# A change to a kernel

A Trainium2 kernel in raw Bass. Each change is traced through the code before it is run; then its result is given, and at the end why.

## The inputs

The reference program's inputs, by name, type and shape:

~~~text
x: float32 [8, 256, 512]
ctx_2048: float32 [8, 256, 512]
g_xattn: float32 [2]
g_ffn: float32 [2]
L0_xattn_w: float32 [512]
L0_xattn_u: float32 [512]
L0_ffn_W1: float32 [2048, 512]
L0_ffn_W2: float32 [512, 2048]
L0_ffn_W3: float32 [2048, 512]
L1_xattn_time_decay: float32 [512]
L1_xattn_time_first: float32 [512]
L1_ffn_gate_w: float32 [8, 512]
L1_ffn_w1: float32 [8, 1024, 512]
L1_ffn_w2: float32 [8, 512, 1024]
L1_ffn_w3: float32 [8, 1024, 512]
~~~

## The kernel

This version passes the check below. Parts that the changes do not touch are left out, as marked.

~~~python
import collections
import itertools
from contextlib import ExitStack
import concourse.bass as bass
from concourse import mybir
F32 = mybir.dt.float32
F16 = mybir.dt.float16
I32 = mybir.dt.int32
ALU = mybir.AluOpType
ACT = mybir.ActivationFunctionType
AX = mybir.AxisListType.X
P = 128
BATCH, T, D = 8, 256, 512
TOK = BATCH * T
NT = 512
NG = TOK // NT
NB = NT // T
C = D // P
W = C * NT
H = 2048
J = H // P
E, I = 8, 1024
IC = I // P
TILES = NT // P
EPS = 1e-5
JITTER2 = 0.02
SW = 256.0
# ... lines 28 to 35 stand in the diff
LIST = E * TOK + SPARE + AHEAD * P
EXPERT = 2 * C * I + IC * D
U = NT
EU = EXPERT // U
UP_PIECES = C * I // U
NU = E * EU
RING = 4
QUEUES = 2
ADD, SUB, MUL, MAXO = ALU.add, ALU.subtract, ALU.mult, ALU.max
# ... lines 45 to 49 left out
STEPS = [("stats", 0, 0), ("r0", 0, 3), ("newton", 1, 0), ("norm", 1, 2), ("kT0", 2, 1), ("e0", 2, 2), ("k0", 2, 3),
         ("kT1", 3, 1), ("e1", 3, 2), ("k1", 3, 3), ("ln", 4, 1), ("den", 4, 2), ("rec", 4, 3), ("num", 5, 2), ("mix", 6, 2),
         ("yT0", 8, 0), ("add0", 8, 0), ("yT1", 8, 1), ("add1", 9, 0), ("r2", 9, 2), ("newton2", 9, 2), ("norm2", 10, 1),
         ("xh", 10, 3)]
TAIL = {"pre": [("xl", 11, 0)],
        "post": [("xT0", 11, 0), ("kt0", 11, 0), ("xl", 11, 0), ("xT1", 11, 1), ("kt1", 11, 2), ("last", 12, 0), ("raw", 12, 0)]}
EARLY = {"stats": (1, 0), "r0": (1, 1), "newton": (1, 3), "norm": (1, 3)}
# ... lines 57 to 62 stand in the diff
            ("h", 1), "yT1", "add1", "r2", "newton2", ("w", 1), "norm2", ("h", 2), "xT0", "xh0", "xl0", "xT1", "xh1",
            "xl1", ("h", 3)]
QORDER = [u for k, u in (x for x in PROLOGUE if isinstance(x, tuple)) if k == "q"]
LATE = {1: 2, 2: 3, 3: 4, 5: 5, 6: 6, 7: 7}
EPILOGUE = [("post", NG - 1, s) for s, _, _ in STEPS + TAIL["post"]] + [("post", NG - 1, s) for s, _ in GATE_STEPS]
# ... lines 68 to 73 left out
def steps_beside(g, j, place):
    n, found = J * g + j, []
    for kind, gb in BRANCHES:
        if (kind, gb) in FIRST:
            steps = [(s,) + EARLY.get(s, (d, at)) if (kind, gb) == ("pre", 1) else (s, d, at) for s, d, at in STEPS + TAIL[kind]]
# ... lines 79 to 84 stand in the diff
    return list(range(first, first + UNITS[g][j]))
LEND, LENT, GIVEN = max(LATE), 26, 30
MORE = 2
def unit_places():
    done = list(itertools.accumulate(n for row in UNITS for n in row))
    last = [-1] * RING + [done[LEND] - 1] * MORE + [done[GIVEN] - 1] * MORE
    uses, places = [0] * (RING + 2 * MORE), []
    for u in range(NU):
# ... lines 93 to 96 left out
        places.append((k, uses[k], last[k]))
        uses[k], last[k] = uses[k] + 1, u
    return places
PLACES = unit_places()
# ... lines 101 to 107 stand in the diff
            order += steps_beside(g, j, 0) + steps_beside(g, j, 1)
# ... lines 109 to 115 stand in the diff
            return ctx.enter_context(nc.sbuf_tensor(name, shape, dt))
        def sem(name):
            return ctx.enter_context(nc.semaphore(name))
        xn_rows = nc.dram_tensor("xn_rows", (TOK + P, 2 * D), F16).ap()
        e16 = nc.dram_tensor("e16", (NU * P, 2 * U), F16).ap()
        row_list = nc.dram_tensor("row_list", (LIST, 2), I32).ap()
        weights = sb("weights", [P, 2 * EXPERT], F32)
        w16 = weights[:, :].bitcast(F16)
        wj = w16.rearrange("p (j w s n) -> p j w s n", j=J, w=3, s=2)
        X = sb("X", [P, NG, TILES, D], F32)
        V = sb("V", [P, W], F32)
        A1 = sb("A1", [P, W], F32)
        E1 = sb("E1", [P, W], F32)
# ... lines 129 to 131 left out
        raw = sb("raw", [P, RING, U], F32)
        halves = sb("halves", [P, RING, 2, U], F16)
        hs = sb("hs", [P, 2, 2, NT], F16)
# ... lines 135 to 144 left out
        ones1 = sb("ones1", [P, P], F16)
        gw = sb("gw", [P, C, E], F32)
        entry = sb("entry", [P, 2, TOK // P, 2], I32)
        ebs = sb("ebs", [P, E], F32)
        dsc = sb("dsc", [P, E], F32)
        blk = sb("blk", [P, 16], F32)
# ... lines 151 to 155 left out
        r4 = [sb(f"r4_{n}", [P, TILES], F32) for n in range(4)]
        a16 = sb("a16", [P, 2, TILES, E], F16)
        cum = sb("cum", [P, E], F32)
        pos = sb("pos", [P, 2, TOK // P], I32)
        cnt = sb("cnt", [P, 6, E], F32)
# ... lines 161 to 170 stand in the diff
        HBANKS = [2, 3, 4, 5, 0, 1]
        side = PS[:, S0:S0 + 2, :].rearrange("p b n -> p (b n)")
        names = """const_in hot_in idn_in gains_th dec_ready eu_ready zeroed
            w_hi w_lo q_bf q_hi q_lo had_out had_hi had_lo spare_in
            v_in stats_done r0_done newton_done norm_done side_full e1_done scan_done den_done ln_done rec_done
            y_done y2_done add_done xh_done xl_done kt_done raw_done xrh_done xrl_done
# ... lines 177 to 182 stand in the diff
        xs_in = [sem(f"xs_in{n}") for n in range(2)]
        w_in = [sem(f"w_in{n}") for n in range(2)]
        q_in = [sem(f"q_in{n}") for n in range(4)]
        wl = [sem(f"expert_in{n}") for n in range(QUEUES)]
        unit_in = [sem(f"unit_in{n}") for n in range(RING + 2 * MORE)]
        unit_out = [sem(f"unit_out{n}") for n in range(RING + 2 * MORE)]
        idx_s = [sem(f"idx_in{n}") for n in range(AHEAD)]
        row_s = [sem(f"rows_in{n}") for n in range(AHEAD)]
        rowT = [sem(f"rows_turned{n}") for n in range(TURNS)]
# ... lines 192 to 199 stand in the diff
        later = lambda t, c: seq(t, c)[:, :, 1:T]
        before = lambda t, c: seq(t, c)[:, :, 0:T - 1]
        half = lambda t, a: t[:, :].rearrange("p (c a t) -> p c a t", c=C, t=T)[:, :, a, :]
        xr = SQ[:, :].bitcast(F16).rearrange("p (i s d) -> p i s d", i=TILES, s=2)
        flat = lambda t: t.rearrange("p r n -> p (r n)")
# ... lines 205 to 211 left out
        def q_dst(u, h):
            return wj[:, bass.ds(u, 4, 4), 2, h, :]
        four = lambda t: t.rearrange("p (j d) -> p j d", d=D)
        raws = [raw[:, k, :] for k in range(RING)] + [X[:, g, i, :] for g in (3, 0) for i in range(MORE)]
        pairs = ([halves[:, k, :, :] for k in range(RING)] +
# ... lines 217 to 223 stand in the diff
        xTf = [xsv[:, n * 2 * D:(n + 1) * 2 * D].rearrange("p (c n) -> p c n", n=P) for n in range(TURNS)]
        sil = [A1[:, 0:I], A1[:, I:2 * I]]
        aTb = [SQ[:, n * I:(n + 1) * I].bitcast(F16) for n in range(2)] + [xsv[:, (2 + n) * 2 * I:(3 + n) * 2 * I] for n in range(2)]
        aTt = [t.rearrange("p (c s n) -> p s c n", s=2, c=IC) for t in aTb]
        aTf = [t.rearrange("p (c n) -> p c n", n=P) for t in aTb]
        hid = [E1[:, n * I:(n + 1) * I].bitcast(F16).rearrange("p (c s n) -> p c s n", s=2, n=P) for n in range(2)]
# ... lines 230 to 235 stand in the diff
            sp.dma_start(gn[:, :], gains).then_inc(s["hot_in"], 16)
            sp.dma_start(xg(0), x_tm[0, :, :]).then_inc(x_in[0], 16)
            sp.dma_start(idn[:, :], ident).then_inc(s["idn_in"], 16)
            def load_q(u):
                sp.dma_start(qstage[u], w2t[:, 4 * u:4 * u + 4, :].rearrange("p j d -> p (j d)")).then_inc(q_in[u], 16)
# ... lines 241 to 244 left out
            sp.dma_start(V[:, :], ctx_cm[0, :, :]).then_inc(s["v_in"], 16)
            sp.dma_start(wstage[0], w13[0, :, :]).then_inc(w_in[0], 16)
            for t, a in CONSTS:
                sp.dma_start(t, a).then_inc(s["const_in"], 16)
# ... lines 249 to 279 left out
            for u in range(NU):
                if u in due:
                    to_channels(due[u])
                sp.wait_ge(s["unit_lo"], u + 1)
                sp.dma_start(e16[u * P:(u + 1) * P, :].rearrange("p (s n) -> p s n", s=2), pairs[PLACES[u][0]]).then_inc(unit_out[PLACES[u][0]], 16)
                load_units(u)
                if u == lent:
                    for k in range(RING, RING + MORE):
                        sp.wait_ge(unit_out[k], 16 * USES[k])
# ... lines 289 to 301 stand in the diff
                for c in range(pieces):
                    if e >= 2 and c == UP_PIECES:
# ... lines 304 to 310 stand in the diff
                gp.wait_ge(s["spare_in"], 48)
                gp.wait_ge(s["pos_done"], g + 1)
                gp.wait_ge(s["const_in"], 16 * len(CONSTS))
                for i in range(g * TILES, (g + 1) * TILES):
                    for k in range(2):
                        gp.indirect_dma_start(row_list, bass.IndirectOffsetOnAxis(ap=pos[:, k, i:i + 1], axis=0),
                                              entry[:, k, i, :], None).then_inc(s["scat_done"], 16)
            roots = [0]
            def root(kind, g, second):
                n = 2 * branch_index(kind, g) + second
                gp.wait_ge(s["stats_done"], 2 * n + 2)
                gp.wait_ge(s["newton_done"], n)
                roots[0] += 1
                gp.tensor_scalar(rt[:, 0, :], mv[:, :, 1], EPS, None, ADD).then_inc(s["gchain"], 1)
                gp.wait_ge(s["gchain"], roots[0])
                gp.tensor_tensor(rt[:, 0, :], rt[:, 0, :], eps[:, 1:2].to_broadcast([P, TILES]), ALU.pow).then_inc(s["r0_done"], 1)
            gp.wait_ge(s["zeroed"], 1)
            root("pre", 0, 0)
            root("pre", 0, 1)
            for g in range(NG):
                for j in range(J):
                    for place in range(4):
# ... lines 333 to 344 stand in the diff
            gp.wait_ge(s["x3_out"], 16 * NG)
            for k in range(RING + MORE, RING + 2 * MORE):
                gp.wait_ge(unit_out[k], 16 * USES[k])
            def first_row(i):
                return gp.value_load(table[0:1, 2, bass.ds(i, 1)], min_val=0, max_val=LIST - P)
            def load_list(i, n, k):
                gp.dma_start(idxt[:, k, :], row_list[bass.ds(first_row(i), P), :]).then_inc(idx_s[k], 16)
            def load_out_list(i, par):
                gp.dma_start(outl[:, par, :], row_list[bass.ds(first_row(i), P), :]).then_inc(out_s[par], 16)
            def gather(i, n, k):
                gp.wait_ge(idx_s[k], 16 * n)
                gp.sem_inc(s["gathers"], 1)
                gp.indirect_dma_start(grow[k], None, xn_rows, bass.IndirectOffsetOnAxis(ap=idxt[:, k, 0:1], axis=0)).then_inc(row_s[k], 16)
            def add_out(i, n, par, last=False):
                if not (isinstance(i, int) and i == 0):
                    gp.wait_ge(ysto[1 - par], 16 * (n - 1 + par))
                    gp.sem_inc(s["gathers"], 1)
                if not last:
                    load_out_list(i + 1, 1 - par)
                gp.wait_ge(s["y_ready"], i + 2)
                gp.sem_inc(s["gathers"], 1)
                gp.indirect_dma_start(out, bass.IndirectOffsetOnAxis(ap=outl[:, par, 0:1], axis=0), yt[par], None, compute_op=ADD).then_inc(ysto[par], 16)
            load_list(0, 1, 0)
            load_list(1, 1, 1)
            gather(0, 1, 0)
            for i in range(2, AHEAD):
# ... lines 371 to 376 stand in the diff
                        gp.wait_ge(rowT[(k - 1) % TURNS], 16 * (AHEAD // TURNS * (n - 1) + (k - 1) // TURNS + 1))
                    gather(i + AHEAD - 1, n + (k > 0), (k + AHEAD - 1) % AHEAD)
                    gp.wait_ge(row_s[k], 16 * n)
                    gp.sem_inc(s["gathers"], 1)
                    load_list(i + AHEAD, n + 1, k)
                add_out(i, (AHEAD // 2) * (n - 1) + k // 2 + 1, k % 2, last)
# ... lines 383 to 396 left out
        def _(act):
            chain = [0]
            def link(ins):
                chain[0] += 1
                ins.then_inc(s["achain"], 1)
                act.wait_ge(s["achain"], chain[0])
# ... lines 403 to 526 left out
            for item in PROLOGUE:
                if isinstance(item, str):
                    run("pre", 0, item)
                elif item[0] != "b":
                    {"w": w_high, "q": q_high, "h": had_high}[item[0]](item[1])
# ... lines 532 to 540 stand in the diff
                act.dma_start_transpose(xTf[k % TURNS], grow[k]).then_inc(rowT[k % TURNS], 16)
            def block(i, n, k):
                par = k % 2
                act.wait_ge(s["h1_done"], i + 1)
                act.wait_ge(s["act_done"], i + 1)
                act.activation(sil[0], h1, ACT.Silu, scale=1.0 / (SW * SX)).then_inc(s["sil_done"], 1)
                if not (isinstance(i, int) and i + TURNS - 1 >= SLOTS):
                    if not (isinstance(i, int) and i == 0):
                        act.wait_ge(s["up_done"], i + 1)
                    turn_rows(i + TURNS - 1, n + (k + TURNS - 1) // AHEAD + 1, (k + TURNS - 1) % AHEAD)
                act.wait_ge(s["act_done"], i + 2)
                if not (isinstance(i, int) and i < 2):
                    act.wait_ge(hidT[(k - 2) % TURNS], 16 * (AHEAD // TURNS * n + (k - 2) // TURNS + 1))
                act.activation(hid[par][:, :, 0, :], act8, ACT.Copy).then_inc(s["aT_used"], 1)
                act.wait_ge(s["aTl_done"], i + 1)
                if not (isinstance(i, int) and i < TURNS):
# ... lines 557 to 562 stand in the diff
            for k in range(AHEAD):
                block(k, 0, k)
            rounds = SLOTS // AHEAD
# ... lines 566 to 571 left out
        def _(ve):
            chain = [0]
            def link(ins):
                chain[0] += 1
                ins.then_inc(s["vchain"], 1)
                ve.wait_ge(s["vchain"], chain[0])
# ... lines 578 to 611 left out
            def run(kind, g, step):
# ... lines 613 to 672 left out
                elif step in ("gate1", "gate1b"):
# ... lines 674 to 677 left out
                    mx1, mx2, w_, sm = (t[:, :] for t in r4)
# ... lines 679 to 698 left out
                    ve.tensor_tensor(f, oh1, oh2, ADD).then_inc(s["d_done"], 1)
                    ve.wait_ge(s["d_done"], g + 1)
                    for i in range(TILES):
# ... lines 702 to 707 stand in the diff
                    ve.wait_ge(s["ex_done"], g + 1)
                    for k, (d, keep) in enumerate(((d1, keep1), (d2, keep2))):
                        link(ve.tensor_tensor(d, d, keep, MUL))
# ... lines 711 to 713 left out
                elif step == "ranked":
                    ve.wait_ge(s["side_full"], FILLS.index((kind, g, "rank")) + 1)
                    rk = side[:, 0:TILES * E].rearrange("p (i e) -> p i e", e=E)
                    wide_i = lambda t: t.rearrange("p (o e) -> p o e", o=1).to_broadcast([P, TILES, E])
                    _, oh1, oh2, _, _, _, _, _, f, tmp = (t[:, :, :] for t in q)
                    link(ve.tensor_tensor(f, rk, wide_i(ebs[:, :]), ADD))
                    for k, oh in enumerate((oh1, oh2)):
                        link(ve.tensor_tensor(tmp, oh, f, MUL))
                        link(ve.tensor_reduce(r4[3][:, :], tmp, AX, ADD))
                        ins = ve.tensor_copy(pos[:, k, g * TILES:(g + 1) * TILES], r4[3][:, :])
# ... lines 724 to 749 left out
                ve.scalar_tensor_tensor(pairs[PLACES[u][0]][:, 1, :], raws[PLACES[u][0]], SW, pairs[PLACES[u][0]][:, 0, :], MUL, SUB).then_inc(s["unit_lo"], 1)
# ... lines 751 to 757 left out
                ve.scalar_tensor_tensor(sg[:, n % 2, :], sg[:, n % 2, :], SH / (SW * SX), bank(BBANK), MUL, MUL).then_inc(s["hid_done"], 1)
# ... lines 759 to 772 left out
            def resid(g):
                ve.wait_ge(s["down_done"], J * (g + 1))
                o = PS[:, OUT0:OUT0 + TILES, :].rearrange("p b n -> p (b n)")
                ve.scalar_tensor_tensor(xg(g), o, sc[:, 2:3], xg(g), MUL, ADD).then_inc(s["resid_done"], 1)
                ve.wait_ge(s["resid_done"], g + 1)
            for item in PROLOGUE:
                if isinstance(item, str):
                    run("pre", 0, item)
                else:
                    {"b": butterflies, "w": w_low, "q": q_low, "h": had_low}[item[0]](item[1])
# ... lines 783 to 794 stand in the diff
            link(ve.memset(cnt[:, 3, :], 1.0))
            link(ve.tensor_tensor_scan(cnt[:, 2, :], cnt[:, 3, :], cnt[:, 1, :], 0.0, MUL, ADD))
            link(ve.tensor_scalar(cnt[:, 4, :], cnt[:, 2, :], 1.0, None, ADD))
            link(ve.tensor_copy(starts[:, :], cnt[:, 4, :]))
            sno3 = sno[:, :].rearrange("p (s o) -> p s o", o=1).to_broadcast([P, COLS, E])
# ... lines 800 to 810 stand in the diff
            link(ve.tensor_scalar(sl[:, 3, :], sl[:, 0, :], 16.0 * (EU // 2 // QUEUES), 16.0 * (UP_PIECES // QUEUES), MUL, ADD))
            link(ve.tensor_copy(table[:, 3, :], sl[:, 3, :]))
            link(ve.tensor_scalar(sl[:, 1, :], sl[:, 0, :], 1.0, None, ALU.is_equal))
            for e in range(3, E, 2):
# ... lines 815 to 821 stand in the diff
                if not (isinstance(i, int) and i == 0):
                    ve.wait_ge(s["aT_used"], i)
                    ve.wait_ge(s["aTl_done"], i)
                ve.scalar_tensor_tensor(sil[1], sil[0], SH / (SW * SX), h3, MUL, MUL).then_inc(s["act_done"], 1)
            def hidden_low(i, par):
                ve.wait_ge(s["aT_used"], i + 1)
                ve.tensor_tensor(hid[par][:, :, 1, :], act8, hid[par][:, :, 0, :], SUB).then_inc(s["aTl_done"], 1)
            def evac_y(i, n, par):
                ve.wait_ge(s["slot_down"], i + 2)
                ve.wait_ge(out_s[par], 16 * n)
                ve.tensor_scalar(yt[par], bank(6 + par), outl_w[:, par, 1:2], None, MUL).then_inc(s["y_ready"], 1)
            ve.memset(cnt[:, 5, 0:1], 0.0).then_inc(s["act_done"], 1)
            ve.memset(cnt[:, 5, 1:2], 0.0).then_inc(s["y_ready"], 1)
            def block(i, n, par):
                hidden(i)
                if not (isinstance(i, int) and i < 2):
                    if not (isinstance(i, int) and i < 4):
                        ve.wait_ge(ysto[par], 16 * (n - 1))
                    evac_y(i - 2, n, par)
# ... lines 841 to 850 stand in the diff
        @blockv.tensor
        def _(te):
            PAIRS = ((0, 0), (0, 1), (1, 0))
            def side_free(fill):
# ... lines 855 to 860 left out
                elif step in ("yT0", "yT1"):
                    te.wait_ge(s["add_done"], 2 * b + a + 1)
                elif step == "last":
# ... lines 864 to 869 stand in the diff
                    te.wait_ge(s["kt_done"], 2 * g + a + 1)
            def run(kind, g, step):
                if (kind, g, step) not in FILLS:
                    return
                b, fill, a = branch_index(kind, g), FILLS.index((kind, g, step)), 2 * int(step.endswith("1"))
                side_free(fill)
                if step in ("kT0", "kT1", "xT0", "xT1"):
                    te.wait_ge(s["idn_in"], 16)
                    te.wait_ge(s["norm_done"], 2 * b + (step[0] == "x") + 1)
                    for c in (a, a + 1):
                        for i in range(TILES):
                            ins = te.transpose(bank(S0 + c - a)[:, i * P:(i + 1) * P], A1[:, i * D + c * P:i * D + (c + 1) * P], idn[:, :])
                elif step in ("yT0", "yT1"):
                    te.wait_ge(s[("y_done", "y2_done")[a // 2]], b + 1)
                    for i in (a, a + 1):
                        for c in range(C):
                            ins = te.transpose(bank(S0 + i - a)[:, c * P:(c + 1) * P], ch(V, c)[:, i * P:(i + 1) * P], idn[:, :])
                elif step == "last":
                    te.wait_ge(s["kt_done"], 2 * g + 2)
                    te.wait_ge(s["const_in"], 16 * len(CONSTS))
# ... lines 890 to 895 stand in the diff
                        o = bank(S0)[:, i * E:(i + 1) * E]
                        te.matmul(o, tris[:, :], a16[:, 0, i, :], start=True, stop=False)
                        ins = te.matmul(o, ones1[:, :], a16[:, 1, i, :], start=False, stop=True)
                ins.then_inc(s["side_full"], 1)
            def up(g, j):
                n = J * g + j
                for bk, w, sem_, free in ((ABANK, 0, "a_done", "sil1_done"), (BBANK, 1, "b_done", "hid_done")):
                    if n:
                        te.wait_ge(s[free], n)
                    for k, (a, b) in enumerate(PAIRS):
                        for c in range(C):
                            ins = te.matmul(bank(bk), wj[:, j, w, a, c * P:(c + 1) * P], xs[:, g % 2, b, c, :],
                                            start=(k == 0 and c == 0), stop=(k == 2 and c == C - 1))
                    ins.then_inc(s[sem_], 1)
            def down(g, j):
# ... lines 911 to 914 left out
                for i in range(TILES):
                    for k, (a, b) in enumerate(PAIRS):
                        ins = te.matmul(bank(OUT0 + i), hs[:, n % 2, b, i * P:(i + 1) * P], wj[:, j, 2, a, :],
                                        start=j == 0 and k == 0, stop=j == J - 1 and k == 2)
                ins.then_inc(s["down_done"], 1)
            for item in PROLOGUE:
                if isinstance(item, str):
                    run("pre", 0, item)
                elif item[0] == "h":
# ... lines 924 to 927 left out
                    for a in range(4):
                        if 4 * b + a >= 6:
                            te.wait_ge(s["had_lo"], 4 * b + a - 5)
                        for n, (k, half) in enumerate((k, half) for k in range(4) for half in range(2)):
                            sign = bin(a & k).count("1") % 2
                            ins = te.matmul(bank(HBANKS[(4 * b + a) % 6]), hads[:, sign, :], wj[:, 4 * b + k, 2, half, :], start=(n == 0), stop=(n == 7))
                        ins.then_inc(s["had_out"], 1)
            te.wait_ge(s["had_lo"], 16)
            for g in range(NG):
                for j in range(J):
# ... lines 938 to 948 left out
                    for step in steps_beside(g, j, 1):
                        run(*step)
# ... lines 951 to 969 stand in the diff
                te.wait_ge(rowT[k], 16 * n)
                if not (isinstance(i, int) and i == 0):
                    te.wait_ge(s["sil_done"], i)
                for n in range(2 * I // NT):
                    if n == I // NT:
                        te.wait_ge(s["act_done"], i + 1)
                    for c in range(C):
                        for m, (b, a) in enumerate(ROWS_FIRST):
                            ins = te.matmul(bank(n), xTt[k][:, b, c, :], weights_of(off, 2 * I // NT * c + n, a),
                                            start=(c == 0 and m == 0), stop=(c == C - 1 and m == 2))
                    if n == I // NT - 1:
                        ins.then_inc(s["h1_done"], 1)
                ins.then_inc(s["up_done"], 1)
            def experts_down(i, n, k, loads, off, after=None):
# ... lines 984 to 988 left out
                for c in range(IC):
                    for m, (b, a) in enumerate(ROWS_FIRST):
                        ins = te.matmul(bank(6 + k % 2), aTt[k][:, b, c, :], weights_of(off, 2 * C * I // U + c, a),
# ... lines 992 to 997 left out
            def block(i, n, k, last=False):
                first, need = isinstance(i, int) and i < 2, []
                if not first:
                    need_down, off_down = load_need(i - 2), load_off(i - 2)
                if not last:
                    off_up = load_off(i + 1)
                if not first:
                    experts_down(i - 2, n + (k - 2) // TURNS, (k - 2) % TURNS, need_down, off_down,
                                 lambda: None if last else need.append(load_need(i + 1)))
                elif not last:
                    need.append(load_need(i + 1))
                if not last:
                    experts_up(i + 1, n + (k + 1) // TURNS, (k + 1) % TURNS, need[0], off_up)
# ... lines 1011 to 1021 left out
def kernel(**inputs):
# ... lines 1023 to 1037 left out
    lower = np.arange(P)
# ... lines 1039 to 1041 left out
    arrays = {
# ... lines 1043 to 1055 left out
        "ones16": np.ones((P, P), np.float16),
        "tok_id": np.stack([np.broadcast_to(lower[:, None] + P * np.arange(TOK // P), (2, P, TOK // P)).transpose(1, 0, 2),
                            np.zeros((P, 2, TOK // P), np.int64)], 3).astype(np.int32),
# ... lines 1059 to 1064 stand in the diff
    }
    arrays = {k: np.ascontiguousarray(v) for k, v in arrays.items()}
    nc = bacc.Bacc("TRN2", target_bir_lowering=False, num_devices=1)
# ... lines 1068 to 1072 left out
~~~

## The check

Each version is built for the chip and then run in the instruction-level simulator with its race detector on. The run must end, and the outputs must be finite and agree with the reference within bounds. A version can fail by a data race, a semaphore race, a deadlock, NaN or inf, wrong values, a read of memory that it has not written, or a refusal by the build. The simulator fills memory that was never written with NaN and refuses most reads of bytes that still belong to an earlier tile. The race detector takes semaphore waits and drains, with what follows from them, as order. Queue order serves between TensorE's matmuls and transposes, except in the row-tile case below; on another engine it does not order a compute instruction's write after an earlier compute instruction's read, whatever the distance. It also counts as data races, when nothing orders them, two engines on one PSUM bank and 32-partition quadrant, reads included; two matmuls from different row tiles of one tiling mode into one bank and quadrant; and two Pool instructions in which different Q7 cores both read or both write the same 16 partitions, the cores being counted from each operand's start partition. A wait on an engine's compute instruction covers its earlier compute instructions. Most reads of SBUF or PSUM bytes last written under another tensor's name are refused, padding included.

## Change 1, to the kernel above

~~~diff
--- before.py
+++ after.py
@@ -28,8 +28,9 @@
 SX = 64.0
 SH = 16.0
 U_TOP = 80.0
-SLOTS = 2 * TOK // P + E - 1
-SPARE = (SLOTS - 2 * TOK // P) * P
+FULL = 2 * (TOK - NT) // E // P
+SLOTS = 2 * TOK // P - FULL + E - 1
+SPARE = (E - 1) * P
 AHEAD = 8
 TURNS = 4
 COLS = SLOTS + AHEAD
@@ -57,6 +58,7 @@
 BRANCHES = [("pre", 0), ("pre", 1), ("pre", 2), ("post", 0), ("pre", 3), ("post", 1), ("post", 2), ("post", 3)]
 FIRST = {("pre", 1): -1, ("pre", 2): 9, ("post", 0): 19, ("pre", 3): 29, ("post", 1): 39, ("post", 2): 49}
 GATE_STEPS = [("gate1", 0), ("gate1b", 0), ("rank", 1), ("gate2", 0), ("ranked", 0)]
+CHOICE = [("total0", 63, 0), ("total", 63, 1), ("chosen", 63, 2)]
 GATES = {0: (31, 37, 38, 40, 40), 1: (51, 57, 58, 59, 59), 2: (61, 62, 62, 63, 63)}
 PROLOGUE = ["stats", "r0", "newton", "norm", ("b", 0), "kT0", "e0", "k0", "kT1", ("q", 0), "e1", "k1", ("b", 3), ("q", 3),
             ("b", 1), "den", "ln", ("q", 1), "rec", ("b", 2), ("q", 2), "num", ("w", 0), "mix", ("h", 0), "yT0", "add0",
@@ -79,6 +81,8 @@
             found += [(kind, gb, s) for s, d, at in steps if FIRST[kind, gb] + d == n and at == place]
         if kind == "post" and gb in GATES:
             found += [(kind, gb, s) for (s, p), at in zip(GATE_STEPS, GATES[gb]) if at == n and p == place]
+        if (kind, gb) == ("post", NG - 2):
+            found += [(kind, gb, s) for s, at, p in CHOICE if at == n and p == place]
     return found
 def chunk_units(g, j):
     first = sum(map(sum, UNITS[:g])) + sum(UNITS[g][:j])
@@ -101,7 +105,7 @@
 USES = collections.Counter(k for k, _, _ in PLACES)
 def bank_fills():
     def of(kind, step):
-        return step in ("kT0", "kT1", "yT0", "yT1", "xT0", "xT1", "rank", "last")
+        return step in ("kT0", "kT1", "yT0", "yT1", "xT0", "xT1", "rank", "last", "total")
     order = [("pre", 0, s) for s in PROLOGUE if isinstance(s, str)]
     for g in range(NG):
         for j in range(J):
@@ -109,7 +113,7 @@
     return [x for x in order + EPILOGUE if of(x[0], x[2])]
 FILLS = bank_fills()
 def build(nc, x_tm, ctx_cm, vecs, gains, w13, w2t, gate_t, ew, had, ident,
-          tri, ones16, tok_id, ebase, desc, blocks, slot_no, spare_rows, zero_rows, out):
+          tri, ones16, tok_id, ebase, desc, blocks, turn_of, slot_no, spare_rows, zero_rows, out):
     ctx = ExitStack()
     with ctx:
         def sb(name, shape, dt):
@@ -161,10 +165,17 @@
         cmp16 = sb("cmp16", [P, E, 16], F32)
         sl = sb("sl", [P, 4, COLS], F32)
         sle = E1[:, 0:COLS * E].rearrange("p (s e) -> p s e", e=E)
+        sle2 = E1[:, COLS * E:2 * COLS * E].rearrange("p (s e) -> p s e", e=E)
         table = sb("table", [P, 4, COLS], I32)
         idxt = sb("idxt", [P, AHEAD, 2], I32)
         outl = sb("outl", [P, 2, 2], I32)
         starts = sb("starts", [P, E], I32)
+        dmod = sb("dmod", [P, E, E], F32)
+        place_of = sb("place_of", [P, E, E], F32)
+        pick = sb("pick", [P, 5, E], F32)
+        cum16 = sb("cum16", [P, E], F16)
+        order = sb("order", [P, E + 1], I32)
+        idxf = sb("idxf", [P, FULL, 2], I32)
         PS = ctx.enter_context(nc.psum_tensor("PS", [P, 8, NT], F32))
         bank = lambda n: PS[:, n, :]
         ABANK, BBANK, OUT0, S0, S1 = 0, 1, 2, 6, 7
@@ -177,6 +188,7 @@
             a_done b_done sil1_done hid_done hh_done hl_done down_done resid_done
             x3_out xn_out d_done ex_done asg_done pos_done scat_done cum_done count_done table_done
             up_done act_done slot_down aT_used aTl_done unit_hi unit_lo h1_done turns
+            total_ready chosen full_h1 full_up full_sil full_act full_hi full_lo full_down full_y full_idx
             y_ready gathers sil_done vchain achain gchain""".split()
         s = {n: sem(n) for n in names}
         x_in = [sem(f"x_in{n}") for n in range(NG)]
@@ -192,8 +204,13 @@
         ysto = [sem(f"y_store{n}") for n in range(2)]
         out_s = [sem(f"out_in{n}") for n in range(2)]
         hidT = [sem(f"hidden_turned{n}") for n in range(TURNS)]
+        full_rows = [sem(f"full_rows{n}") for n in range(FULL)]
+        full_rowT = [sem(f"full_rows_turned{n}") for n in range(FULL)]
+        full_hidT = [sem(f"full_hidden_turned{n}") for n in range(FULL)]
+        full_sto = [sem(f"full_store{n}") for n in range(FULL)]
         entry_w = entry[:, :, :, :].bitcast(F32)
         outl_w = outl[:, :, :].bitcast(F32)
+        idxf_w = idxf[:, :, :].bitcast(F32)
         xg = lambda g: X[:, g, :, :].rearrange("p i d -> p (i d)")
         ch = lambda t, c, n=1: t[:, c * NT:(c + n) * NT]
         seq = lambda t, c: ch(t, c).rearrange("p (a t) -> p a t", t=T)
@@ -217,7 +234,7 @@
                  [X[:, g, MORE + i, :].bitcast(F16).rearrange("p (s n) -> p s n", s=2) for g in (3, 0) for i in range(MORE)])
         blockv = ctx.enter_context(nc.Block())
         CONSTS = [(hads[:, :, :], had), (tris[:, :], tri), (ones1[:, :], ones16),
-                  (entry[:, :, :, :], tok_id), (ebs[:, :], ebase), (dsc[:, :], desc), (blk[:, :], blocks),
+                  (entry[:, :, :, :], tok_id), (ebs[:, :], ebase), (dsc[:, :], desc), (blk[:, :], blocks), (dmod[:, :, :], turn_of),
                   (sno[:, :], slot_no), (gw[:, :, :], gate_t)]
         grow = [X[:, n // TILES, n % TILES, :].bitcast(F16) for n in range(AHEAD)]
         xsv = xs[:, :, :, :, :].rearrange("p g a c n -> p (g a c n)")
@@ -230,6 +247,12 @@
         hidf = [E1[:, n * I:(n + 1) * I].bitcast(F16) for n in range(2)]
         act8 = sil[1].rearrange("p (c n) -> p c n", n=P)
         yt = [V[:, n * D:(n + 1) * D] for n in range(2)]
+        full_row = [X[:, 2, n, :].bitcast(F16) for n in range(FULL)]
+        fsil = [flat(raw[:, 2 * n:2 * n + 2, :]) for n in range(2)]
+        fact8 = fsil[1].rearrange("p (c n) -> p c n", n=P)
+        fhidf = [halves[:, 2 * n:2 * n + 2, :, :].rearrange("p r s n -> p (r s n)") for n in range(2)]
+        fhid = [t.rearrange("p (c s n) -> p c s n", s=2, n=P) for t in fhidf]
+        fyt = [hs[:, n, :, :].rearrange("p s n -> p (s n)").bitcast(F32) for n in range(2)]
         @blockv.sync
         def _(sp):
             sp.dma_start(vec[:, :, :], vecs).then_inc(s["hot_in"], 16)
@@ -289,13 +312,16 @@
                     sp.dma_start(xg(3), x_tm[3, :, :]).then_inc(x_in[3], 16)
             for k in range(RING + 2 * MORE):
                 sp.wait_ge(unit_out[k], 16 * USES[k])
-            sp.wait_ge(s["down_done"], NG * J)
             pieces = EU // 2
             wreg = w16.rearrange("p (b c n) -> p b c n", b=2, c=pieces)
-            e16v = e16.rearrange("(e c u p) n -> e c p u n", e=E, c=pieces, u=2)
+            sp.wait_ge(s["chosen"], 1)
             for e in range(E):
+                if e < 2:
+                    sp.wait_ge(s["down_done"], NG * J - (J // 2 if e == 0 else 0))
                 if e == 2:
+                    sp.wait_ge(s["full_down"], FULL)
                     sp.wait_ge(s["table_done"], 1)
+                base = sp.value_load(order[0:1, e:e + 1], min_val=0, max_val=(E - 1) * EU * P)
                 if e >= 2:
                     first = sp.value_load(starts[0:1, e - 2:e - 1], min_val=1, max_val=SLOTS + 1)
                     sp.wait_ge(s["up_done"], first)
@@ -304,7 +330,13 @@
                         sp.wait_ge(s["slot_down"], first)
                     if e * pieces + c >= QUEUES:
                         sp.wait_ge(wl[c % QUEUES], 16 * ((e * pieces + c) // QUEUES))
-                    sp.dma_start(wreg[:, e % 2, c, :].rearrange("p (u n) -> p u n", u=2), e16v[e, c, :, :, :]).then_inc(wl[c % QUEUES], 16)
+                    sp.dma_start(wreg[:, e % 2, c, :].rearrange("p (u n) -> p u n", u=2),
+                                 e16[bass.ds(base + c * 2 * P, 2 * P), :].rearrange("(u p) n -> p u n", u=2)).then_inc(wl[c % QUEUES], 16)
+                if e == 0:
+                    sp.wait_ge(s["b_done"], J * (NG - 1))
+                    for a in range(FULL):
+                        sp.wait_ge(full_rows[a], 16)
+                        sp.dma_start_transpose(xTf[a], full_row[a]).then_inc(full_rowT[a], 16)
         @blockv.gpsimd
         def _(gp):
             def scatter(g):
@@ -333,12 +365,28 @@
                         for kind, gb, step in steps_beside(g, j, place):
                             if step in ("r0", "r2"):
                                 root(kind, gb, step == "r2")
-                            if step == "ranked" and gb < NG - 2:
+                            if step == "ranked":
                                 scatter(gb)
             root("post", NG - 1, 0)
-            scatter(NG - 2)
+            def full_add(a):
+                gp.wait_ge(s["full_y"], a + 1)
+                gp.sem_inc(s["gathers"], 1)
+                gp.indirect_dma_start(out, bass.IndirectOffsetOnAxis(ap=idxf[:, a, 0:1], axis=0), fyt[a % 2], None, compute_op=ADD).then_inc(full_sto[a], 16)
+            gp.wait_ge(s["chosen"], 1)
+            gp.wait_ge(s["scat_done"], 16 * 2 * (TOK - NT) // P)
+            gp.sem_inc(s["gathers"], 1)
+            most = gp.value_load(order[0:1, E:E + 1], min_val=0, max_val=(E - 1) * TOK)
+            gp.dma_start(idxf[:, :, :], row_list[bass.ds(most, FULL * P), :].rearrange("(a p) o -> p a o", p=P)).then_inc(s["full_idx"], 16)
+            gp.wait_ge(s["xn_out"], 32 * (NG - 1))
+            gp.wait_ge(s["x3_out"], 16 * (NG - 1))
+            gp.wait_ge(s["full_idx"], 16)
+            gp.sem_inc(s["gathers"], 1)
+            for a in range(FULL):
+                gp.indirect_dma_start(full_row[a], None, xn_rows[0:TOK - NT, :], bass.IndirectOffsetOnAxis(ap=idxf[:, a, 0:1], axis=0)).then_inc(full_rows[a], 16)
             root("post", NG - 1, 1)
             scatter(NG - 1)
+            for a in range(FULL - 1):
+                full_add(a)
             gp.wait_ge(s["table_done"], 1)
             gp.wait_ge(s["scat_done"], 16 * 2 * TOK // P)
             gp.wait_ge(s["xn_out"], 32 * NG)
@@ -371,6 +419,9 @@
                 load_list(i, 1, i)
                 gather(i - 1, 1, i - 1)
             load_out_list(0, 0)
+            full_add(FULL - 1)
+            for a in range(FULL):
+                gp.wait_ge(full_sto[a], 16)
             def block(i, n, k, last=False):
                 if not last:
                     if not (isinstance(i, int) and i == 0):
@@ -532,9 +583,42 @@
             for g in range(NG):
                 for j in range(J):
                     chunk(g, j)
-            for step in EPILOGUE:
-                run(*step)
             h1 = PS[:, 0:2, :].rearrange("p b n -> p (b n)")
+            def full_silu(a):
+                act.wait_ge(s["full_h1"], a + 1)
+                act.wait_ge(s["full_act"], a)
+                if a == 0:
+                    act.wait_ge(s["unit_lo"], NU)
+                act.activation(fsil[0], h1, ACT.Silu, scale=1.0 / (SW * SX)).then_inc(s["full_sil"], 1)
+            def full_high(a):
+                act.wait_ge(s["full_act"], a + 1)
+                if a == 0:
+                    for k in range(RING):
+                        act.wait_ge(unit_out[k], 16 * USES[k])
+                if a >= 2:
+                    act.wait_ge(full_hidT[a - 2], 16)
+                    act.wait_ge(s["full_down"], a - 1)
+                act.activation(fhid[a % 2][:, :, 0, :], fact8, ACT.Copy).then_inc(s["full_hi"], 1)
+                act.wait_ge(s["full_lo"], a + 1)
+                if a == 0:
+                    act.wait_ge(s["b_done"], NG * J)
+                    for n in range(FULL):
+                        act.wait_ge(full_rowT[n], 16)
+                act.sem_inc(s["turns"], 1)
+                act.dma_start_transpose(aTf[2 + a % 2], fhidf[a % 2]).then_inc(full_hidT[a], 16)
+            def last(*steps):
+                for step in steps:
+                    run("post", NG - 1, step)
+            last("r0", "norm", "e0", "e1", "ln", "rec")
+            full_silu(0)
+            full_high(0)
+            last("r2")
+            full_silu(1)
+            last("norm2", "xh", "kt0", "kt1")
+            full_high(1)
+            last("gate1b")
+            full_silu(2)
+            full_high(2)
             def turn_rows(i, n, k):
                 act.wait_ge(row_s[k], 16 * n)
                 act.sem_inc(s["turns"], 1)
@@ -557,6 +641,7 @@
                     act.wait_ge(s["slot_down"], i + 2 - TURNS)
                 act.sem_inc(s["turns"], 1)
                 act.dma_start_transpose(aTf[k % TURNS], hidf[par]).then_inc(hidT[k % TURNS], 16)
+            act.wait_ge(s["full_down"], FULL)
             act.wait_ge(s["xn_out"], 32 * NG)
             for k in range(TURNS - 1):
                 turn_rows(k, 1, k)
@@ -702,6 +787,27 @@
                         link(ve.tensor_copy(a16[:, 1, i, :], cum[:, :]))
                         tt(cum[:, :], cum[:, :], q[8][:, i, :], ADD)
                     ve.tensor_copy(a16[:, 0, :, :], f).then_inc(s["asg_done"], 1)
+                elif step == "total0":
+                    ve.tensor_copy(cum16[:, :], cum[:, :]).then_inc(s["total_ready"], 1)
+                elif step == "chosen":
+                    ve.wait_ge(s["side_full"], FILLS.index((kind, g, "total")) + 1)
+                    count, tmp, one, base = (pick[:, n, :] for n in range(4))
+                    mx, w_, first = (r4[n][:, 0:1] for n in (0, 2, 3))
+                    wide_k = lambda t: t.rearrange("p (o e) -> p o e", o=1).to_broadcast([P, E, E])
+                    link(ve.tensor_copy(count, side[:, 0:E]))
+                    link(ve.tensor_reduce(mx, count, AX, MAXO))
+                    link(ve.tensor_scalar(tmp, count, mx, None, ALU.is_equal))
+                    link(ve.tensor_tensor(tmp, tmp, dsc[:, :], MUL))
+                    link(ve.tensor_reduce(w_, tmp, AX, MAXO))
+                    link(ve.tensor_scalar(one, dsc[:, :], w_, None, ALU.is_equal))
+                    link(ve.tensor_tensor(tmp, one, ebs[:, :], MUL))
+                    link(ve.tensor_reduce(first, tmp, AX, ADD))
+                    link(ve.tensor_scalar(place_of[:, :, :], dmod[:, :, :], first, None, ALU.is_equal))
+                    link(ve.tensor_tensor(cmp16[:, :, 0:E], place_of[:, :, :], wide_k(ebs[:, :]), MUL))
+                    link(ve.tensor_reduce(base, cmp16[:, :, 0:E], AX, ADD))
+                    link(ve.tensor_scalar(tmp, base, float(EU * P) / TOK, None, MUL))
+                    link(ve.tensor_copy(order[:, 0:E], tmp))
+                    ve.tensor_copy(order[:, E:E + 1], base[:, 0:1]).then_inc(s["chosen"], 1)
                 elif step == "gate2":
                     d1, d2, keep1, keep2 = (t[:, :, :] for t in q[4:8])
                     sm = r4[3][:, :]
@@ -783,12 +889,50 @@
             for g in range(NG):
                 for j in range(J):
                     chunk(g, j)
+            h3 = PS[:, 2:4, :].rearrange("p b n -> p (b n)")
+            def full_hidden(a):
+                ve.wait_ge(s["full_sil"], a + 1)
+                ve.wait_ge(s["full_up"], a + 1)
+                ve.wait_ge(s["full_hi"], a)
+                ve.wait_ge(s["full_lo"], a)
+                ve.scalar_tensor_tensor(fsil[1], fsil[0], SH / (SW * SX), h3, MUL, MUL).then_inc(s["full_act"], 1)
+            def full_low(a):
+                ve.wait_ge(s["full_hi"], a + 1)
+                ve.tensor_tensor(fhid[a % 2][:, :, 1, :], fact8, fhid[a % 2][:, :, 0, :], SUB).then_inc(s["full_lo"], 1)
+            def full_out(a):
+                ve.wait_ge(s["full_down"], a + 1)
+                ve.wait_ge(s["full_idx"], 16)
+                if a >= 2:
+                    ve.wait_ge(full_sto[a - 2], 16)
+                ve.tensor_scalar(fyt[a % 2], bank(4 + a % 2), idxf_w[:, a, 1:2], None, MUL).then_inc(s["full_y"], 1)
+            def last(*steps):
+                for step in steps:
+                    run("post", NG - 1, step)
             resid(NG - 1)
-            for step in EPILOGUE:
-                run(*step)
+            last("stats", "newton", "k0", "k1", "den", "num", "mix")
+            full_hidden(0)
+            last("add0")
+            full_low(0)
+            last("add1", "newton2", "xl")
+            full_hidden(1)
+            full_low(1)
+            last("raw", "gate1", "gate1b")
+            full_out(0)
+            last("gate2", "ranked")
             ve.tensor_copy(a16[:, 0, 0, :], cum[:, :]).then_inc(s["cum_done"], 1)
+            full_hidden(2)
+            full_low(2)
+            full_out(1)
             ve.wait_ge(s["count_done"], 1)
-            link(ve.tensor_copy(cnt[:, 0, :], bank(S1)[:, 0:E]))
+            link(ve.tensor_copy(cnt[:, 5, :], bank(S1)[:, 0:E]))
+            total3 = cnt[:, 5, :].rearrange("p (o e) -> p o e", o=1).to_broadcast([P, E, E])
+            link(ve.tensor_tensor(cmp16[:, :, 0:E], place_of[:, :, :], total3, MUL))
+            link(ve.tensor_reduce(cnt[:, 0, :], cmp16[:, :, 0:E], AX, ADD))
+            link(ve.tensor_scalar(cnt[:, 0, 0:1], cnt[:, 0, 0:1], float(-FULL * P), None, ADD))
+            base, step_ = pick[:, 3, :], pick[:, 4, :]
+            link(ve.tensor_scalar(base[:, 0:1], base[:, 0:1], float(FULL * P), None, ADD))
+            link(ve.tensor_tensor(step_[:, 0:E - 1], base[:, 1:E], base[:, 0:E - 1], SUB))
+            link(ve.tensor_scalar(step_[:, E - 1:E], base[:, E - 1:E], -1.0, float(E * TOK), MUL, ADD))
             wide16 = cnt[:, 0, :].rearrange("p (e o) -> p e o", o=1).to_broadcast([P, E, 16])
             link(ve.tensor_tensor(cmp16[:, :, :], wide16, blk[:, :].rearrange("p (o j) -> p o j", o=1).to_broadcast([P, E, 16]), ALU.is_gt))
             link(ve.tensor_reduce(cnt[:, 1, :], cmp16[:, :, :], AX, ADD))
@@ -800,11 +944,14 @@
             cum3 = cnt[:, 2, :].rearrange("p (o e) -> p o e", o=1).to_broadcast([P, COLS, E])
             link(ve.tensor_tensor(sle[:, :, :], sno3, cum3, ALU.is_ge))
             link(ve.tensor_reduce(sl[:, 0, :], sle[:, :, :], AX, ADD))
+            step3 = step_.rearrange("p (o e) -> p o e", o=1).to_broadcast([P, COLS, E])
+            link(ve.tensor_tensor(sle2[:, :, :], sle[:, :, :], step3, MUL))
+            link(ve.tensor_reduce(sl[:, 3, :], sle2[:, :, :], AX, ADD))
             link(ve.tensor_tensor(sle[:, :, :], sle[:, :, :], cum3, MUL))
             link(ve.tensor_reduce(sl[:, 1, :], sle[:, :, :], AX, MAXO))
             link(ve.tensor_tensor(sl[:, 2, :], sno[:, :], sl[:, 1, :], SUB))
             link(ve.tensor_scalar(sl[:, 2, :], sl[:, 2, :], float(P), None, MUL))
-            link(ve.scalar_tensor_tensor(sl[:, 2, :], sl[:, 0, :], float(TOK), sl[:, 2, :], MUL, ADD))
+            link(ve.scalar_tensor_tensor(sl[:, 2, :], sl[:, 3, :], base[:, 0:1], sl[:, 2, :], ADD, ADD))
             link(ve.tensor_copy(table[:, 2, :], sl[:, 2, :]))
             link(ve.tensor_scalar(sl[:, 0, :], sl[:, 0, :], float(E - 1), None, ALU.min))
             link(ve.tensor_copy(table[:, 0, :], sl[:, 0, :]))
@@ -815,7 +962,7 @@
                 link(ve.scalar_tensor_tensor(sl[:, 1, :], sl[:, 0, :], float(e), sl[:, 1, :], ALU.is_equal, ADD))
             link(ve.tensor_scalar(sl[:, 1, :], sl[:, 1, :], float(2 * EXPERT), None, MUL))
             ve.tensor_copy(table[:, 1, :], sl[:, 1, :]).then_inc(s["table_done"], 1)
-            h3 = PS[:, 2:4, :].rearrange("p b n -> p (b n)")
+            full_out(2)
             def hidden(i):
                 ve.wait_ge(s["sil_done"], i + 1)
                 ve.wait_ge(s["up_done"], i + 2)
@@ -841,10 +988,11 @@
                 hidden_low(i, par)
             for i in range(4):
                 block(i, i // 2, i % 2)
-            with ve.Fori(2, (SLOTS - 1) // 2, 1) as m:
+            with ve.Fori(2, SLOTS // 2, 1) as m:
                 for par in range(2):
                     block(2 * m + par, m, par)
-            block(SLOTS - 1, (SLOTS - 1) // 2, 0)
+            for i in range(SLOTS // 2 * 2, SLOTS):
+                block(i, i // 2, i % 2)
             for i in (SLOTS - 2, SLOTS - 1):
                 ve.wait_ge(ysto[i % 2], 16 * (i // 2))
                 evac_y(i, i // 2 + 1, i % 2)
@@ -864,6 +1012,8 @@
                     te.wait_ge(s["raw_done"], g + 1)
                 elif step == "rank":
                     te.wait_ge(s["pos_done"], g + 1)
+                elif step == "total":
+                    te.wait_ge(s["chosen"], 1)
                 elif kind == "pre":
                     te.wait_ge(s["xl_done"], 2 * g + a + 1)
                 else:
@@ -890,6 +1040,9 @@
                     for i in range(TILES):
                         for c in range(C):
                             ins = te.matmul(bank(S0)[:, i * E:(i + 1) * E], ch(E1, c)[:, i * P:(i + 1) * P], gw[:, c, :], start=(c == 0), stop=(c == C - 1))
+                elif step == "total":
+                    te.wait_ge(s["total_ready"], 1)
+                    ins = te.matmul(bank(S0)[:, 0:E], ones1[:, :], cum16[:, :], start=True, stop=True)
                 elif step == "rank":
                     te.wait_ge(s["asg_done"], g + 1)
                     for i in range(TILES):
@@ -951,19 +1104,73 @@
                     if n:
                         down((n - 1) // J, (n - 1) % J)
             down(NG - 1, J - 1)
-            for step in EPILOGUE:
-                run(*step)
+            ROWS_FIRST = ((0, 0), (0, 1), (1, 0))
+            xTt = [t.rearrange("p (s c) n -> p s c n", s=2) for t in xTf]
+            def weights_of(off, unit, half):
+                return w16[:, bass.ds(off + (2 * unit + half) * U, U)]
+            def full_up(a, *banks):
+                for n in banks:
+                    if a == 0 and n == 0:
+                        for queue in wl:
+                            te.wait_ge(queue, 16 * UP_PIECES // QUEUES)
+                        te.wait_ge(s["sil1_done"], NG * J)
+                        te.wait_ge(s["hid_done"], NG * J)
+                        te.wait_ge(s["resid_done"], NG)
+                    if n == 0:
+                        te.wait_ge(full_rowT[a], 16)
+                        te.wait_ge(s["full_sil"], a)
+                    if n == I // NT:
+                        te.wait_ge(s["full_act"], a)
+                    for c in range(C):
+                        for m, (b, h) in enumerate(ROWS_FIRST):
+                            ins = te.matmul(bank(n), xTt[a][:, b, c, :], weights_of(0, 2 * I // NT * c + n, h),
+                                            start=(c == 0 and m == 0), stop=(c == C - 1 and m == 2))
+                    if n == I // NT - 1:
+                        ins.then_inc(s["full_h1"], 1)
+                    if n == 2 * I // NT - 1:
+                        ins.then_inc(s["full_up"], 1)
+            def full_down(a, part):
+                if part == 0:
+                    for queue in wl:
+                        te.wait_ge(queue, 16 * (EU // 2) // QUEUES)
+                    te.wait_ge(full_hidT[a], 16)
+                    if a >= 2:
+                        te.wait_ge(s["full_y"], a - 1)
+                for c in range(part * IC // 2, (part + 1) * IC // 2):
+                    for m, (b, h) in enumerate(ROWS_FIRST):
+                        ins = te.matmul(bank(4 + a % 2), aTt[2 + a % 2][:, b, c, :], weights_of(0, 2 * C * I // U + c, h),
+                                        start=(c == 0 and m == 0), stop=(c == IC - 1 and m == 2))
+                if part == 1:
+                    ins.then_inc(s["full_down"], 1)
+            def last(*steps):
+                for step in steps:
+                    run("post", NG - 1, step)
+            last("kT0", "kT1")
+            full_up(0, 0, 1, 2, 3)
+            last("yT0")
+            full_up(1, 0)
+            last("yT1")
+            full_up(1, 1, 2, 3)
+            last("xT0")
+            full_down(0, 0)
+            last("xT1")
+            full_down(0, 1)
+            last("last")
+            full_up(2, 0, 1)
+            last("rank")
+            full_up(2, 2, 3)
             te.wait_ge(s["cum_done"], 1)
             te.wait_ge(s["pos_done"], NG)
             te.matmul(bank(S1)[:, 0:E], ones1[:, :], a16[:, 0, 0, :], start=True, stop=True).then_inc(s["count_done"], 1)
+            for a in range(1, FULL):
+                full_down(a, 0)
+                full_down(a, 1)
+            te.wait_ge(s["full_sil"], FULL)
+            te.wait_ge(s["full_act"], FULL)
             te.wait_ge(s["table_done"], 1)
             te.sem_inc(s["slot_down"], 1)
             te.sem_inc(s["up_done"], 1)
             load = lambda row, i, top: te.value_load(table[0:1, row, bass.ds(i, 1)], min_val=0, max_val=top)
-            ROWS_FIRST = ((0, 0), (0, 1), (1, 0))
-            xTt = [t.rearrange("p (s c) n -> p s c n", s=2) for t in xTf]
-            def weights_of(off, unit, half):
-                return w16[:, bass.ds(off + (2 * unit + half) * U, U)]
             def experts_up(i, n, k, loads, off):
                 for queue in wl:
                     te.wait_ge(queue, loads)
@@ -1059,6 +1266,7 @@
         "ebase": wide(TOK * np.arange(E), np.float32),
         "desc": wide(E - np.arange(E), np.float32),
         "blocks": wide(P * np.arange(16), np.float32),
+        "turn_of": np.broadcast_to(TOK * ((lower[:E] - lower[:E, None]) % E), (P, E, E)).astype(np.float32),
         "slot_no": wide(np.arange(COLS), np.float32),
         "spare_rows": np.stack([TOK + np.arange(LIST) % P, np.zeros(LIST, np.int64)], 1).astype(np.int32).reshape(P, 2 * LIST // P),
         "zero_rows": np.zeros((P, D), np.float32),
~~~

### Trace

1. Hunks in order.
 - Constants: FULL = 2·1536//8//128 = 3; SLOTS 39 → 36; SPARE stays 896; COLS 47 → 44.
 - CHOICE adds `total0`, `total` and `chosen` at chunk 63; `bank_fills` gains `total`.
 - New SBUF: `dmod`, `place_of`, `pick`, `cum16`, `order`, `idxf`, and the view `sle2` in E1.
 - New semaphores: the `full_*` set, `total_ready`, `chosen`.
 - Views: `full_row` in X[:,2], `fsil` in raw, `fhid` in halves, `fyt` in hs.
 - SP loads weights in a rotated expert order and turns three row blocks.
 - Pool does scatter(2) in the loop, then reads the list, gathers, and issues `full_add`.
 - ACT, VE and TE interleave the last post branch with three full blocks on banks 0..5.
 - VE rebuilds the slot table; its loop ends change.

2. Expert choice. `dmod[s,e]` = TOK·((e−s)%8), so equality with `first` = TOK·e0 holds at e = (e0+s)%8, a rotation. `base` holds TOK·e, and `order` = 1.5·base, at most 21504 = 7·24·128. The last SP slice ends at 21504+11·256+256 = 24576 = NU·P. Are there always 384 entries? Groups 0..2 give 3072 assignments over 8 experts, so the largest has at least 384, and ranks run in token order. Every gathered id is therefore below 1536, inside `xn_rows[0:TOK - NT, :]`.

3. Who writes `cum16` and side? `total0` copies `cum` after the gate1b of group 2. TE waits `total_ready`, and `side_free` for this fill follows the rank fill, whose consumer gives `pos_done` 3. That comes from `ranked` at chunk 63 place 0, before `total0`. The next fill, kT0, waits `chosen`. The later write of `cum` follows chain waits that cover the copy's read.

4. Slot table. `base[0]` gains 384 and count 0 loses 384. The steps telescope to base[idx], and idx 8 gives 8·2048. The remaining 3712 assignments need at most 29+7 = 36 slots, which equals SLOTS. Overrun is largest at column 43 with 29 used: 14·128+128 = 1920, and LIST leaves 896+1024 = 1920, an exact fit. A first expert of zero blocks gives `starts` = 1, allowed by min_val=1. `sl[:,3]` is consumed before it is overwritten. `sle2` ends at column 704 of E1's 2048.

5. Weight region 0 covers j = 0..7. SP waits `down_done` 56, meaning downs 0..55, including group 3's j ≤ 7; e=1 waits 64. Per-queue loads are serial: 8 up pieces give 64 on each queue, all 12 give 96. TE waits `16 * UP_PIECES // QUEUES` and later 96. Each queue waits its previous load before another is issued, so partial counts cannot mislead. e=2 reuses region 0 after `full_down` 3.

6. Row buffers. `full_row` overwrites X[:,2] after `xn_out` 96 and `x3_out` 48. Could group 3's stores supply part of those counts? Their issue lines are left out. Group 3's x3 depends on VE `add1`, which follows `full_low(0)`, hence `full_hi`, `full_sil`, `full_h1`, `full_rowT`, `full_rows`, hence the Pool gathers issued after that very wait. Those increments cannot exist yet. `xTf[0..2]` lies in xs[:,0], and SP waits `b_done` 48, the end of group 2's ups. `aTf[2]` and `aTf[3]` lie in xs[:,1], and ACT waits `b_done` 64.

7. Transposes. The Trainium skill's DMA page says two transposing streams in flight corrupt each other. ACT waits all three `full_rowT` counts before its first turn. The later `turn_rows` are also on ACT. SP issues none after its three in the printed lines.

8. Shared buffers. `fsil[0]` is written after `unit_lo` NU, whose low halves need ACT's high halves and the raw loads. `fhid` is written after the RING `unit_out` totals. For a=2, `full_high` waits `full_hidT[0]` and `full_down` ≥ 1, covering fhid[0] and aTf[2]. `fsil[1]` is rewritten after `full_hi` a and `full_lo` a. `fyt` in hs is written after `full_down`, a TE completion after every read of hs; fyt[0]'s reuse waits `full_sto[0]`.

9. PSUM. The first full up waits `sil1_done` 64, `hid_done` 64 and `resid_done` 4, freeing banks 0..5. The next up waits `full_sil` for banks 0 and 1 and `full_act` for 2 and 3. Downs use 4,5,4, and the third waits `full_y` 1. Side work stays in 6 and 7. The main ups wait `full_sil` and `full_act` 3. The PSUM page's bank × quadrant rule is met.

10. Deadlock check.
 - Block 0: ACT silu(0) needs TE up(0), which needs rows, Pool and `chosen`; VE stands at `full_hidden(0)` after `mix`. TE then does yT0, VE `add0` and low(0), and ACT completes high(0).
 - Block 1: TE up(1,0) needs `full_sil` 1; yT1 frees on `add0`; banks 2 and 3 need `full_act` 1. ACT silu(1) then norm2 and xh; VE xl then hidden(1). TE down(0,0) needs hidT[0], already issued. ACT kt1 needs xT1, then high(1).
 - Block 2: rank waits gate1b; up(2,2) needs `full_act` 2; VE hidden(2) follows `ranked`; high(2) follows. VE out(1) needs `full_down` 2, and TE passes because `cum_done` precedes hidden(2).
 - Tail: Pool passes `table_done` before needing `full_y` 3, and VE gives `table_done` before `full_out(2)`. `full_sto[0]` is issued before that. No cycle appears.

11. `full_add` accumulates into `out` with no wait between blocks 0 and 1, and before `x3_out` 64. The DMA page says overlapping accumulates can be lost. One expert names each token once, and all ids are below 1536, so real rows are disjoint from each other and from group 3's rows; groups 0..2 are covered by `x3_out` 48. Could a detector take the whole tensor? The kept `scatter` issues eight unordered indirect writes into `row_list` in a passing kernel, which fits judging by actual rows, though it does not prove it for a plain store beside an indirect one. All `full_sto` are awaited before any `add_out`.

12. The list read follows `scat_done` 384 and is awaited through `full_idx` before scatter(3). VE's loop runs blocks 4..35 with an empty remainder, then evacuates 34 and 35 with counts 17 and 18. Loop tails of ACT, Pool and TE for 36 slots are left out, as are the branches showing which engine handles each post step; nothing printed contradicts the new lists.

13. No fault is established. The riskiest new access is `full_add` on `out` beside group 3's store, closed by the disjoint rows that `idxf` names, with `x3_out` 48 covering the rest. The remaining doubt lies there and in the unseen loop tails. The forecast is a pass.

Verdict before the run: it passes the check (chance of passing: 73 in 100).

### Result

The version passed the check. It also gave the right result on a Trainium2 chip.

## Why change 1 passed

A near version failed with a data race:

~~~text
RaceCondition: Serialization hazard (transpose DMA then transpose DMA): the earlier instruction completes at semaphore $242 >= 16 and engine Activation has only waited for $242 >= 0 when the current instruction issues; two descriptor streams (different issuing engines or SWDGE queues) may have crossbar transposes in flight at the same time. On trn2 both complete with status ok while whole source rows can land in the wrong columns of both destinations. Make that engine wait for the value the earlier instruction completes at, its full completion count: a smaller count, or waiting only until the earlier instruction has issued, is not enough.
Earlier instruction:
[cut]
~~~

From that version to this one:

~~~diff
--- before.py
+++ after.py
@@ -322,8 +322,8 @@
                     sp.wait_ge(s["full_down"], FULL)
                     sp.wait_ge(s["table_done"], 1)
+                base = sp.value_load(order[0:1, e:e + 1], min_val=0, max_val=(E - 1) * EU * P)
                 if e >= 2:
                     first = sp.value_load(starts[0:1, e - 2:e - 1], min_val=1, max_val=SLOTS + 1)
                     sp.wait_ge(s["up_done"], first)
-                base = sp.value_load(order[0:1, e:e + 1], min_val=0, max_val=(E - 1) * EU * P)
                 for c in range(pieces):
                     if e >= 2 and c == UP_PIECES:
@@ -383,5 +383,5 @@
             gp.sem_inc(s["gathers"], 1)
             for a in range(FULL):
-                gp.indirect_dma_start(full_row[a], None, xn_rows, bass.IndirectOffsetOnAxis(ap=idxf[:, a, 0:1], axis=0)).then_inc(full_rows[a], 16)
+                gp.indirect_dma_start(full_row[a], None, xn_rows[0:TOK - NT, :], bass.IndirectOffsetOnAxis(ap=idxf[:, a, 0:1], axis=0)).then_inc(full_rows[a], 16)
             root("post", NG - 1, 1)
             scatter(NG - 1)
@@ -603,4 +603,6 @@
                 if a == 0:
                     act.wait_ge(s["b_done"], NG * J)
+                    for n in range(FULL):
+                        act.wait_ge(full_rowT[n], 16)
                 act.sem_inc(s["turns"], 1)
                 act.dma_start_transpose(aTf[2 + a % 2], fhidf[a % 2]).then_inc(full_hidT[a], 16)
~~~

The easiest place to break is ACT's first hidden-row transpose in `full_high(0)`. SP has just issued three row transposes, `sp.dma_start_transpose(xTf[a], full_row[a]).then_inc(full_rowT[a], 16)`, and ACT is a different descriptor stream.

Without the added loop, the work feeding block 0 proves only the first turn complete. `full_up(0, 0, 1, 2, 3)` waits `full_rowT[0]`, and `full_h1` and `full_act` carry that to ACT. `full_rowT[1]` and `full_rowT[2]` are waited only in later ups, and the `b_done` 64 wait says nothing about those two. The near version's message fits this: Activation had waited for `$242 >= 0` where 16 was needed. `$242` is likely one of those two; the message's pair is cut.

The passing version has `for n in range(FULL):` with `act.wait_ge(full_rowT[n], 16)` before the transpose, the full completion count of all three. ACT's later transposes follow in the same stream, and SP issues no further ones in the printed lines.

The deciding rule is stated by both the message and the Trainium skill's DMA page: a second transposing stream waits for the first's full completion count, or both destinations can be silently corrupted. The near version was not run on a chip as far as shown; this version gave the right result there.

The trace in hindsight. Step 7 decided it: "ACT waits all three `full_rowT` counts before its first turn", the wait missing from the near version.

The recounts agree: FULL 3, SLOTS 36, a list overrun of 1920 rows, queue counts 64 and 96, and `sle2` ending at column 704. In step 12, slots 34 and 35 each wait 17 stores and use list count 18.

Step 6 rested on left-out lines for the issue of the `x3_out` and `xn_out` stores, and step 12 on left-out loop tails. Step 11 guessed how the detector treats disjoint rows of `out`. The pass settles these for the checker on the tested inputs; the correct chip result agrees but proves no ordering.

To carry over. When a change adds DMA transposes on a second issuing engine, check that the later stream waits for the full completion count of every transpose of the earlier stream, including those whose data the current block does not use.
